# A change to a kernel

A Trainium2 kernel in Tile for eight cores. Each change is traced through the code before it is run; then its result is given, and at the end why.

## The inputs

From the reference program:

~~~python
kernel_name = 'mk_conv_seq_d1_conv_nhwc256_r4_6969c6'
~~~

The reference program's inputs, by name, type and shape, before any split over the cores:

~~~text
x: bfloat16 [16, 56, 56, 64]
L0_conv_mask_h: bfloat16 [8, 56, 56]
L0_conv_mask_w: bfloat16 [8, 56, 56]
L0_conv_pos_w: bfloat16 [3, 3, 1, 64]
L0_conv_pos_b: bfloat16 [64]
L0_conv_ln1_g: bfloat16 [64]
L0_conv_ln1_b: bfloat16 [64]
L0_conv_q_w: bfloat16 [64, 64]
L0_conv_q_b: bfloat16 [64]
L0_conv_k_w: bfloat16 [64, 64]
L0_conv_k_b: bfloat16 [64]
L0_conv_v_w: bfloat16 [64, 64]
L0_conv_v_b: bfloat16 [64]
L0_conv_lepe_w: bfloat16 [5, 5, 1, 64]
L0_conv_lepe_b: bfloat16 [64]
L0_conv_out_w: bfloat16 [64, 64]
L0_conv_out_b: bfloat16 [64]
L0_conv_ln2_g: bfloat16 [64]
L0_conv_ln2_b: bfloat16 [64]
L0_conv_fc1_w: bfloat16 [64, 256]
L0_conv_fc1_b: bfloat16 [256]
L0_conv_fc2_w: bfloat16 [256, 64]
L0_conv_fc2_b: bfloat16 [64]
~~~

## The kernel

This version passes the check below. Lines that stand in the diff are not repeated here, as marked.

~~~python
from concourse import mybir, bass
from concourse.libnrt import PhysicalAddress, get_dma_mask_from_physical, logical_to_physical_core_id
from concourse.kernels.custom_comms.operand import DstId, remote_transfer
AF = mybir.ActivationFunctionType
ALU = mybir.AluOpType
AX = mybir.AxisListType
BF = mybir.dt.bfloat16
F32 = mybir.dt.float32
H = 56
NH = 8
CH = 8
NCH = 7
TOK = CH * H
EPS = 1e-6
SCALE = 8 ** -0.5
LN_SHIFT = 10.0
RANKS = 8
def to_rank0(node_id_4, logical):
    phys = lambda lg: logical_to_physical_core_id(lg, node_id_4, trn_type="TRN2")
    me = logical % RANKS
    dst = phys(logical - me)
    masks = [get_dma_mask_from_physical(phys(logical - me + r), dst) for r in range(RANKS)]
    return me, dst, masks[me], sum(bin(m).count("1") for m in masks)
def input_shard_spec():
    return {"x": (("core_a", "core_b", "hbm"), None, None, None)}
def kernel(tc, ins, outs):
    nc = tc.nc
    g = lambda n: ins["L0_conv_" + n][tuple(slice(None) for _ in ins["L0_conv_" + n].shape)]
    out = outs[0]
    mm = nc.tensor.matmul
    V = nc.vector
    S = nc.scalar
    P_ = nc.gpsimd
    E_ = mybir.EngineType
    with (
        tc.sbuf_pool(name="cst", bufs=1) as cst,
        tc.sbuf_pool(name="big", bufs=1) as big,
# ... lines 38 to 44 stand in the diff
        xt = big.tile([112, 56, 64], BF, name="xt")
        xsrc = ins["x"][:, :, :, :].rearrange("b h w c -> (b h) w c")
        nc.sync.dma_start(out=xt[:, 0:28, :], in_=xsrc[:, 0:28, :])
        nc.sync.dma_start(out=xt[:, 28:56, :], in_=xsrc[:, 28:56, :])
        vrow = {}
        def ld(tile_, base, names, eng):
            r = 0
            for n in names:
                src = g(n)
                if n in ("pos_w", "lepe_w"):
                    src, cnt = src.rearrange("a b o c -> (a b o) c"), (9 if n == "pos_w" else 25)
                elif n == "fc1_b":
                    src, cnt = src.rearrange("(m f) -> m f", m=4), 4
                else:
                    src, cnt = src[None, :], 1
                eng.dma_start(out=tile_[r:r + cnt, 0, :], in_=src)
                vrow[n] = base + r
# ... lines 62 to 78 stand in the diff
                         pattern=[[-1, 128]], channel_multiplier=1)
        V.memset(mq[32:64], 0.0)
# ... lines 81 to 92 stand in the diff
            hv = hm[32 * k:32 * k + 32, :]
            P_.affine_select(out=hv, in_=hv, compare_op=ALU.is_ge, fill=0.0, base=0,
                             pattern=[[-8, 4]], channel_multiplier=1)
            P_.affine_select(out=hv, in_=hv, compare_op=ALU.is_ge, fill=0.0, base=7,
                             pattern=[[8, 4]], channel_multiplier=-1)
        attcm = tc.sbuf_pool(name="att", bufs=1)
        att = attcm.__enter__()
        kt = att.tile([128, 64, 64], BF, name="kt")
        qe = att.tile([128, 4, 56, 56], BF, name="qe")
# ... lines 102 to 108 stand in the diff
        for t in vp:
            for sl in (t[:, 0:2, :], t[:, 58:60, :], t[:, 2:58, 0:1], t[:, 2:58, 29:30]):
                P_.memset(sl, 0.0)
        P_.memset(kt[:, 0:56, 56:64], 0.0)
        P_.memset(kt[:, 56:64, :], 0.0)
        P_.memset(eq[:, :, :, 56:64], 0.0)
        P_.memset(vs[0][:].rearrange("p a b -> p (a b)").bitcast(F32), 0.0)
        P_.memset(dwl[:].rearrange("p a b c d -> p (a b c d)").bitcast(F32), 0.0)
# ... lines 117 to 129 stand in the diff
            V.tensor_copy(tile_[:, 1, :], tile_[:, 0, :])
            pv = msp.tile([128, 48], F32, name="pv", tag="ms")
            mm(pv[:, 0:n], lhsT=tile_[:], rhs=ident[0:n, 0:n], start=True, stop=True)
            V.tensor_copy(vec[:, base:base + n], pv[:, 0:n])
            V.tensor_copy(vecb[:, base:base + n], pv[:, 0:n])
        for t in xp:
            for sl in (t[:, 0:1, :], t[:, 57:58, :], t[:, 1:57, 0:1], t[:, 1:57, 29:30]):
                V.memset(sl, 0.0)
        dwp = cst.tile([128, 2, 2, 3, 64], BF, name="dwp")
        V.memset(dwp[:].rearrange("p a b c d -> p (a b c d)").bitcast(F32), 0.0)
        avg = cst.tile([128, 128], BF, name="avg")
        V.memset(avg[:], 0.0)
        V.memset(avg[0:64, 0:64], 1.0 / 64)
        V.memset(avg[64:128, 64:128], 1.0 / 64)
        od = cst.tile([128, 2, 2, 2, 8], BF, name="od")
        V.memset(od[:], 0.0)
        for n2 in range(2):
            V.memset(od[0:64, n2, 0, n2, :], 1.0)
            V.memset(od[64:128, n2, 1, n2, :], 1.0)
        eps_t = cst.tile([128, 1], F32, name="eps_t")
        V.memset(eps_t[:], EPS)
        shift_t = cst.tile([128, 1], F32, name="shift_t")
# ... lines 152 to 162 stand in the diff
            V.tensor_copy(rid[64 * p:64 * p + 64, p, :], iid[64 * p:64 * p + 64, :])
        cen = cst.tile([128, 128], BF, name="cen")
        V.tensor_tensor(cen[:], ident[:], avg[:], ALU.subtract)
        id2 = cst.tile([64, 2, 64], BF, name="id2")
        V.tensor_copy(id2[:, 0, :], ident[0:64, 0:64])
        V.tensor_copy(id2[:, 1, :], ident[0:64, 0:64])
        identp = cst.tile([128, 4, 2, 16], BF, name="identp")
        V.tensor_copy(identp[:], ident[:].rearrange("p (i j r) -> p j i r", i=2, j=4))
        def diag(eng, dst, a, K, dx, base):
            hs = slice(64 * a, 64 * a + 64)
            src = vecb[hs, base:base + K * K].rearrange("p (y x) -> p y x", y=K)[:, :, dx:dx + 1]
            eng.tensor_tensor(dst, iid[hs].unsqueeze(1).to_broadcast([64, K, 64]),
                              src.to_broadcast([64, K, 64]), ALU.mult)
        warmup(14)
        vecprep(rows0, 10, 0)
        for p in range(2):
            for dx in range(3):
                wpos = p + dx - 1
                pair, a = wpos // 2, wpos % 2
# ... lines 182 to 198 stand in the diff
        fb = cst.tile([128, 8], F32, name="fb")
        def dense1():
            vecprep(rows1, 5, 10)
            pw = msp.tile([128, 192], F32, name="pw", tag="ms")
            mm(pw[:], lhsT=id2[:], rhs=w64[:], start=True, stop=True)
            V.tensor_copy(wraw[:, 0:3, :], pw[:].rearrange("p (a b) -> p a b", a=3))
            V.tensor_scalar(wgt[:, 0:3, :], wraw[:, 0:3, :], vc("ln1_g"), None, ALU.mult)
        def dense2():
            pwc = msp.tile([128, 3, 64], F32, name="pwc", tag="ms")
            mm(pwc[:], lhsT=cen[:], rhs=wgt[:, 0:3, :], start=True, stop=True)
            pb = msp.tile([128, 8], F32, name="pb", tag="ms")
            for i in range(2):
                hs = slice(64 * i, 64 * i + 64)
                for k in range(3):
                    mm(pb[hs, k:k + 1], lhsT=wraw[hs, k, :], rhs=vcb("ln1_b")[hs], start=True, stop=True)
            for i in range(2):
                hs = slice(64 * i, 64 * i + 64)
                V.tensor_copy(qbd[hs, hs], pwc[hs, 0, :])
                V.tensor_scalar(kbd[hs, hs], pwc[hs, 1, :], SCALE, None, ALU.mult)
            V.tensor_copy(vg[:], pwc[:, 2, :])
            V.tensor_tensor(fb[:, 0:3], pb[:, 0:3], vec[:, vrow["q_b"]:vrow["q_b"] + 3], ALU.add)
            V.tensor_scalar(fb[:, 1:2], fb[:, 1:2], SCALE, None, ALU.mult)
        mmax = cst.tile([128, 8], F32, name="mmax")
        msub = cst.tile([128, 8, 56], F32, name="msub")
        et = [cst.tile([128, 8, 56], BF, name=f"et{ax}") for ax in range(2)]
        def mask1():
            V.tensor_reduce(mmax[:], mq[:], axis=AX.X, op=ALU.max)
            V.tensor_tensor(msub[:], mq[:], mmax[:].unsqueeze(2).to_broadcast([128, 8, 56]), ALU.subtract)
            S.activation(eq[:, :, 0, 0:56], msub[:], AF.Exp)
            V.tensor_copy(eq[:, :, 1, 0:56], eq[:, :, 0, 0:56])
        def mask2(ax):
            pe_ = msp.tile([128, 8, 56], F32, name="pe", tag="ms")
            hs = slice(64 * ax, 64 * ax + 56)
# ... lines 232 to 243 stand in the diff
                    pair, a = wpos // 2, wpos % 2
                    diag(P_, dwl[64 * a:64 * a + 64, p, pair + 1], a, 5, dx, vrow["lepe_w"])
        def late1():
            pw = ptp.tile([128, 320], F32, name="pw", tag="pt")
            mm(pw[:], lhsT=id2[:], rhs=w64l[:], start=True, stop=True)
            V.tensor_copy(wraw[:, 3:8, :], pw[:].rearrange("p (a b) -> p a b", a=5))
            V.tensor_scalar(wgt[:, 3:7, :], wraw[:, 4:8, :], vc("ln2_g"), None, ALU.mult)
# ... lines 251 to 267 stand in the diff
            mm(po[:, 0:1], lhsT=obd[:], rhs=kvb[:], start=True, stop=True)
# ... lines 269 to 278 stand in the diff
        xh2 = big.tile([128, 56, 56], BF, name="xh2")
        st = {}
        def stats_c(src, key):
            pc = msp.tile([128, TOK], F32, name="pc", tag="ms")
            mm(pc[:], lhsT=cen[:], rhs=src, start=True, stop=True)
            sq = wk.tile([128, TOK], BF, name="sq", bufs=3)
            S.activation(sq[:], pc[:], AF.Square)
            st["sq", key] = sq
        def stats_v(key):
            pvv = msp.tile([128, TOK], F32, name="pvv", tag="ms")
            mm(pvv[:], lhsT=avg[:], rhs=st["sq", key][:], start=True, stop=True)
            lv = wk.tile([128, TOK], F32, name="lv")
            S.activation(lv[:], pvv[:], AF.Ln, bias=eps_t[:])
            rs = wk.tile([128, TOK], BF, name="rs", bufs=3)
            S.activation(rs[:], lv[:], AF.Exp, scale=-0.5)
            st["rs", key] = rs
        x1f = lambda c: x1[:, CH * c:CH * c + CH, :].rearrange("p h w -> p (h w)")
        def a_conv(c, p):
            r0 = CH * c
            if p == 0:
                st["px", c] = msp.tile([128, 2, CH, 28], F32, name="px", tag="ms")
            px = st["px", c]
            mats = []
            for s in range(2):
                pair = s - 1 if p == 0 else s
                for dy in range(3):
                    mats.append((dwp[:, p, s, dy, :], dy, pair))
            mats.append((rid[:, p, :], 1, 0))
            for k, (wt, dy, pair) in enumerate(mats):
                for i in range(2):
                    mm(px[64 * i:64 * i + 64, p], lhsT=wt,
                       rhs=xp[i][:, r0 + dy:r0 + dy + CH, 1 + pair:29 + pair],
                       start=(k == 0), stop=(k == len(mats) - 1))
        def a_x1(c):
            x1v = x1[:, CH * c:CH * c + CH, :].rearrange("p h (w a) -> p a h w", a=2)
            V.tensor_scalar(x1v, st["px", c][:], vc("pos_b"), None, ALU.add)
        def a_norm(c):
            xh = wk.tile([128, CH, 56], BF, name="xh")
            V.tensor_tensor(xh[:].rearrange("p h w -> p (h w)"), x1f(c), st["rs", c][:], ALU.mult)
            st["xh", c] = xh
# ... lines 319 to 332 stand in the diff
        def a_v(c):
            r0 = CH * c
            xh = st["xh", c]
            pv_ = msp.tile([128, CH, 64], F32, name="pv_", tag="ms")
            for rr in range(CH):
# ... lines 338 to 351 stand in the diff
                hs = slice(64 * i, 64 * i + 56)
                for n2 in range(2):
                    o_ = vst[hs, :, 128 * n2:128 * n2 + 128].rearrange("p r (j y) -> p r j y", j=4)
# ... lines 355 to 361 stand in the diff
                for hf in range(2):
                    for im in range(2):
                        ps_ = slice(64 * im + 32 * hf, 64 * im + 32 * hf + 32)
                        if ax == 0:
                            lhsT, rhs = kt[ps_, r, :], qe[ps_, :, r, :]
                        else:
                            lhsT, rhs = kt[ps_, :, r], qe[ps_, :, :, r]
                        mm(lg[64 * im:64 * im + 64, hf, 224 * rr:224 * rr + 224], lhsT=lhsT, rhs=rhs,
# ... lines 370 to 391 stand in the diff
            S.activation(ls[:], nd[:, 1], AF.Ln, scale=float(2.718281828459045 ** -LN_SHIFT))
            rr_ = wk.tile([128, 4, 56], F32, name="rr")
# ... lines 394 to 412 stand in the diff
                            yield "step"
        filler = lepe_steps()
        def fill(n):
            for _ in range(n):
                if next(filler, "gap") == "gap":
                    return
        identv = ident[:].rearrange("p (j i r) -> p i j r", j=4, i=2)
        def h_v(c):
            pt = ptp.tile([128, CH, 64], F32, name="pt", tag="pt")
# ... lines 422 to 430 stand in the diff
        def t1a(c):
            w0 = CH * c
            pp_ = msp.tile([128, CH, 56], F32, name="pp_", tag="ms")
            mm(pp_[:], lhsT=operm[:], rhs=ot[:, w0:w0 + CH, :], start=True, stop=False)
            mm(pp_[:], lhsT=obd[:], rhs=lep[:, w0:w0 + CH, :], start=False, stop=True)
# ... lines 436 to 448 stand in the diff
                a_norm(c0)
            if ok(c2):
                a_conv(c2, 0)
            if ok(c0):
                a_qk(c0)
            if ok(c1):
                stats_v(c1)
            if ok(c2):
                a_conv(c2, 1)
            if ok(c0):
                a_qe(c0, (0, 1))
            if ok(c2):
                a_x1(c2)
# ... lines 462 to 529 stand in the diff
                t1d(t - 3)
            if 0 <= t - 1 < NCH:
                stats_c(x2f(t - 1), ("t", t - 1))
# ... lines 533 to 614 stand in the diff
~~~

## The check

Each version is built for the chip and then run in the instruction-level simulator with its race detector on. The run must end, and the outputs must be finite and agree with the reference within bounds. A version can fail by a data race, a semaphore race, a deadlock, NaN or inf, wrong values, a read of memory that it has not written, or a refusal by the build. The simulator fills memory that was never written with NaN and refuses most reads of bytes that still belong to an earlier tile. Tile gives a tile its slot at its first write; tiles of one tag take their slots in the order in which the code first writes them, while other ready work may be reordered; a deadlock over slots is found when the kernel is built. The race detector takes semaphore waits and drains, with what follows from them, as order. Queue order serves between TensorE's matmuls and transposes, except in the row-tile case below; on another engine it does not order a compute instruction's write after an earlier compute instruction's read, whatever the distance. It also counts as data races, when nothing orders them, two engines on one PSUM bank and 32-partition quadrant, reads included; two matmuls from different row tiles of one tiling mode into one bank and quadrant; and two Pool instructions in which different Q7 cores both read or both write the same 16 partitions, the cores being counted from each operand's start partition. A wait on an engine's compute instruction covers its earlier compute instructions. Most reads of SBUF or PSUM bytes last written under another tensor's name are refused, padding included.

## Change 1, to the kernel above

~~~diff
--- before.py
+++ after.py
@@ -38,7 +38,9 @@
         tc.sbuf_pool(name="wk", bufs=2) as wk,
         tc.sbuf_pool(name="pp", bufs=4) as ppool,
     ):
-        apcm = tc.psum_pool(name="ap", bufs=8)
+        lgcm = tc.psum_pool(name="lg", bufs=2)
+        lgp = lgcm.__enter__()
+        apcm = tc.psum_pool(name="ap", bufs=4)
         msp = apcm.__enter__()
         mansched = tc.manual_schedule(engines={E_.PE, E_.Activation, E_.DVE})
         mansched.__enter__()
@@ -62,17 +64,14 @@
                 r += cnt
         rows0 = cst.tile([10, 2, 64], BF, name="rows0")
         rows1 = cst.tile([5, 2, 64], BF, name="rows1")
-        rows2 = cst.tile([33, 2, 64], BF, name="rows2")
+        rows2 = cst.tile([34, 2, 64], BF, name="rows2")
         w64 = cst.tile([64, 3, 64], BF, name="w64")
         w64l = cst.tile([64, 5, 64], BF, name="w64l")
         mq = cst.tile([128, 8, 56], BF, name="mq")
-        w2s = cst.tile([128, 4, 64], BF, name="w2s")
-        f2row = cst.tile([1, 64], BF, name="f2row")
+        w2s = cst.tile([128, 2, 64], BF, name="w2s")
         ld(rows0, 0, ["pos_w", "pos_b"], S)
         ld(rows1, 10, ["ln1_g", "ln1_b", "q_b", "k_b", "v_b"], S)
         S.preload_act_table_set("natural_log_exp_and_others")
-        for i, n in enumerate(["q_w", "k_w", "v_w"]):
-            nc.sync.dma_start(out=w64[:, i, :], in_=g(n)[:, :])
         ident = cst.tile([128, 128], BF, name="ident")
         V.memset(ident[:], 1.0)
         P_.affine_select(out=ident[:], in_=ident[:], compare_op=ALU.is_equal, fill=0.0, base=0,
@@ -81,12 +80,12 @@
         V.memset(mq[96:128], 0.0)
         nc.sync.dma_start(out=mq[0:56], in_=g("mask_w").rearrange("n q k -> q n k"))
         nc.sync.dma_start(out=mq[64:120], in_=g("mask_h").rearrange("n q k -> q n k"))
-        ld(rows2, 15, ["lepe_w", "lepe_b", "out_b", "ln2_g", "ln2_b", "fc1_b"], nc.sync)
+        for i, n in enumerate(["q_w", "k_w", "v_w"]):
+            nc.sync.dma_start(out=w64[:, i, :], in_=g(n)[:, :])
+        ld(rows2, 15, ["lepe_w", "lepe_b", "out_b", "ln2_g", "ln2_b", "fc1_b", "fc2_b"], nc.sync)
         nc.sync.dma_start(out=w64l[:, 0, :], in_=g("out_w")[:, :])
         nc.sync.dma_start(out=w64l[:, 1:5, :], in_=g("fc1_w").rearrange("c (m f) -> c m f", m=4))
-        for i in range(2):
-            nc.sync.dma_start(out=w2s[64 * i:64 * i + 64], in_=g("fc2_w").rearrange("(m f) c -> f m c", m=4))
-        nc.sync.dma_start(out=f2row[:], in_=g("fc2_b")[None, :])
+        nc.sync.dma_start(out=w2s[:], in_=g("fc2_w").rearrange("(m f) c -> f m c", m=2))
         hm = cst.tile([128, 4], F32, name="hm")
         P_.memset(hm[:], 1.0)
         for k in range(4):
@@ -102,7 +101,7 @@
         eq = cst.tile([128, 8, 2, 64], BF, name="eq")
         dwl = cst.tile([128, 2, 3, 5, 64], BF, name="dwl")
         obd = cst.tile([128, 128], BF, name="obd")
-        f1bd = cst.tile([128, 4, 128], BF, name="f1bd")
+        f1 = cst.tile([128, 2, 128], BF, name="f1")
         xp = [big.tile([128, 58, 30], BF, name=f"xp{i}") for i in range(2)]
         vp = [big.tile([128, 60, 30], BF, name=f"vp{i}") for i in range(2)]
         vs = [att.tile([128, CH, 272], BF, name=f"vs{i}") for i in range(NCH)]
@@ -117,13 +116,12 @@
         for t in vs[1:]:
             P_.memset(t[:].rearrange("p a b -> p (a b)").bitcast(F32), 0.0)
         P_.memset(obd[:], 0.0)
-        P_.memset(f1bd[:], 0.0)
         warm = msp.tile([128, 4, 128], F32, name="warm", tag="ms")
         def warmup(n):
             for k in range(n):
                 mm(warm[:, k % 4], lhsT=ident[:], rhs=ident[:], start=True, stop=True)
-        vec = cst.tile([128, 48], F32, name="vec")
-        vecb = cst.tile([128, 48], BF, name="vecb")
+        vec = cst.tile([128, 49], F32, name="vec")
+        vecb = cst.tile([128, 49], BF, name="vecb")
         vc = lambda n, k=0: vec[:, vrow[n] + k:vrow[n] + k + 1]
         vcb = lambda n, k=0: vecb[:, vrow[n] + k:vrow[n] + k + 1]
         def vecprep(tile_, n, base):
@@ -152,11 +150,9 @@
         V.memset(shift_t[:], -LN_SHIFT)
         qbd = cst.tile([128, 128], BF, name="qbd")
         kbd = cst.tile([128, 128], BF, name="kbd")
-        ones1 = cst.tile([1, 128], BF, name="ones1")
         rid = cst.tile([128, 2, 64], BF, name="rid")
         for t in (qbd, kbd, rid):
             V.memset(t[:], 0.0)
-        V.memset(ones1[:], 1.0)
         iid = cst.tile([128, 64], BF, name="iid")
         V.tensor_tensor(iid[:], ident[:, 0:64], ident[:, 64:128], ALU.add)
         for p in range(2):
@@ -182,17 +178,6 @@
                 s = pair + 1 if p == 0 else pair
                 diag(V, dwp[64 * a:64 * a + 64, p, s], a, 3, dx, vrow["pos_w"])
         warmup(16)
-        for q in range(7):
-            ps = msp.tile([128, 4, 2, 56], F32, name="ms", tag="ms")
-            for k in range(4):
-                w2 = 4 * q + k
-                mm(ps[:, k], lhsT=xt[:, 2 * w2:2 * w2 + 2, :], rhs=ident[0:112, 0:112], start=True, stop=True)
-            for i in range(2):
-                o_ = xp[i][:, 1:57, 1 + 4 * q:5 + 4 * q].rearrange("p h w -> p w h")
-                if i == 0:
-                    V.tensor_copy(o_, ps[:, :, i, :])
-                else:
-                    S.copy(o_, ps[:, :, i, :])
         wraw = cst.tile([128, 8, 64], BF, name="wraw")
         wgt = cst.tile([128, 7, 64], BF, name="wgt")
         vg = cst.tile([128, 64], BF, name="vg")
@@ -232,12 +217,27 @@
             for n in range(8):
                 mm(pe_[:, n], lhsT=eq[hs, n], rhs=ident[hs, hs], start=True, stop=True)
             V.tensor_copy(et[ax][:], pe_[:])
+        mask1()
+        for q in range(7):
+            ps = msp.tile([128, 4, 2, 56], F32, name="ms", tag="ms")
+            for k in range(4):
+                w2 = 4 * q + k
+                mm(ps[:, k], lhsT=xt[:, 2 * w2:2 * w2 + 2, :], rhs=ident[0:112, 0:112], start=True, stop=True)
+            for i in range(2):
+                o_ = xp[i][:, 1:57, 1 + 4 * q:5 + 4 * q].rearrange("p h w -> p w h")
+                if i == 0 and q < 4:
+                    V.tensor_copy(o_, ps[:, :, i, :])
+                else:
+                    S.copy(o_, ps[:, :, i, :])
+            if q == 3:
+                dense1()
+            if q == 6:
+                dense2()
         kvb = cst.tile([128, 1], BF, name="kvb")
         ob = cst.tile([128, 1], F32, name="ob")
         operm = cst.tile([128, 128], BF, name="operm")
-        f2b = cst.tile([128, 64], F32, name="f2b")
         def late0():
-            vecprep(rows2, 33, 15)
+            vecprep(rows2, 34, 15)
             for p in range(2):
                 for dx in range(5):
                     wpos = p + dx - 2
@@ -251,17 +251,19 @@
         def late2():
             pwc = ptp.tile([128, 4, 64], F32, name="pwc", tag="pt")
             mm(pwc[:], lhsT=cen[:], rhs=wgt[:, 3:7, :], start=True, stop=True)
+            V.tensor_copy(f1[:].rearrange("p m f -> p (m f)"), pwc[:].rearrange("p a b -> p (a b)"))
             for i in range(2):
                 hs = slice(64 * i, 64 * i + 64)
                 V.tensor_copy(obd[hs, hs], wraw[hs, 3, :])
-                V.tensor_copy(f1bd[hs, :, hs], pwc[hs])
         def late3():
-            pb = ptp.tile([128, 8], F32, name="pb", tag="pt")
-            for i in range(2):
-                hs = slice(64 * i, 64 * i + 64)
-                for k in range(4):
-                    mm(pb[hs, k:1 + k], lhsT=wraw[hs, 4 + k, :], rhs=vcb("ln2_b")[hs], start=True, stop=True)
-            V.tensor_tensor(fb[:, 3:7], pb[:, 0:4], vec[:, vrow["fc1_b"]:vrow["fc1_b"] + 4], ALU.add)
+            pb = ptp.tile([128, 2], F32, name="pb", tag="pt")
+            for m in range(2):
+                mm(pb[:, m:m + 1], lhsT=wraw[0:64, 4 + 2 * m:6 + 2 * m, :].rearrange("p a b -> p (a b)"),
+                   rhs=vcb("ln2_b")[0:64], start=True, stop=True)
+            r = vrow["fc1_b"]
+            for h in range(2):
+                hs = slice(64 * h, 64 * h + 64)
+                V.tensor_tensor(fb[hs, 3:5], pb[hs, :], vec[hs, r + h:r + h + 3:2], ALU.add)
             V.tensor_copy(kvb[:], fb[:, 2:3])
         def late4():
             po = ptp.tile([128, 132], F32, name="po", tag="pt")
@@ -269,10 +271,6 @@
             mm(po[:, 4:132], lhsT=identp[:], rhs=obd[:], start=True, stop=True)
             V.tensor_tensor(ob[:], po[:, 0:1], vc("out_b"), ALU.add)
             V.tensor_copy(operm[:], po[:, 4:132])
-        def late5():
-            pf = ptp.tile([128, 64], F32, name="pf", tag="pt")
-            mm(pf[:], lhsT=ones1[:], rhs=f2row[:], start=True, stop=True)
-            V.tensor_copy(f2b[:], pf[:])
         x1 = big.tile([128, 56, 56], BF, name="x1")
         vw = big.tile([128, 56, 56], BF, name="vw")
         x2 = big.tile([128, 56, 56], BF, name="x2")
@@ -319,14 +317,14 @@
         def a_qk(c):
             r0 = CH * c
             xhf = st["xh", c][:].rearrange("p h w -> p (h w)")
-            pq = msp.tile([128, TOK], F32, name="pq", tag="ms")
-            mm(pq[:], lhsT=qbd[:], rhs=xhf, start=True, stop=True)
+            lg = lgp.tile([128, 2, 512], F32, name="lg")
+            pq, pk = lg[:, 0, 0:TOK], lg[:, 1, 0:TOK]
+            mm(pq, lhsT=qbd[:], rhs=xhf, start=True, stop=True)
             qb_ = wk.tile([128, CH, 56], BF, name="qb")
-            V.tensor_scalar(qb_[:].rearrange("p h w -> p (h w)"), pq[:], fb[:, 0:1], None, ALU.add)
+            V.tensor_scalar(qb_[:].rearrange("p h w -> p (h w)"), pq, fb[:, 0:1], None, ALU.add)
             st["qb", c] = qb_
-            pk = msp.tile([128, CH, 56], F32, name="pk", tag="ms")
-            mm(pk[:], lhsT=kbd[:], rhs=xhf, start=True, stop=True)
-            S.activation(kt[:, r0:r0 + CH, 0:56], pk[:], AF.Identity, bias=fb[:, 1:2])
+            mm(pk, lhsT=kbd[:], rhs=xhf, start=True, stop=True)
+            V.tensor_scalar(kt[:, r0:r0 + CH, 0:56], pk.rearrange("p (h w) -> p h w", h=CH), fb[:, 1:2], None, ALU.add)
         def a_qe(c, ns):
             for n in ns:
                 V.tensor_scalar(qe[:, n, CH * c:CH * c + CH, :], st["qb", c][:], hm[:, n:n + 1], None, ALU.mult)
@@ -338,14 +336,14 @@
                 for i in range(2):
                     hs = slice(64 * i, 64 * i + 64)
                     mm(pv_[64 * i:64 * i + 56, rr], lhsT=xh[hs, rr, :], rhs=vg[hs, :], start=True, stop=True)
-            pvps = []
+            pvp = msp.tile([128, 2, CH, 28], F32, name="pvp", tag="ms")
             for i in range(2):
                 hs = slice(64 * i, 64 * i + 64)
-                pvp = msp.tile([128, CH, 28], F32, name="pvp", tag="ms")
                 for a in range(2):
-                    mm(pvp[64 * a:64 * a + 64], lhsT=vg[hs, :],
+                    mm(pvp[64 * a:64 * a + 64, i], lhsT=vg[hs, :],
                        rhs=xh[hs].rearrange("p h (w a) -> p a h w", a=2)[:, a], start=True, stop=True)
-                S.activation(vp[i][:, 2 + r0:2 + r0 + CH, 1:29], pvp[:], AF.Identity, bias=fb[:, 2:3])
+            for i in range(2):
+                S.activation(vp[i][:, 2 + r0:2 + r0 + CH, 1:29], pvp[:, i], AF.Identity, bias=fb[:, 2:3])
             vevac(vs[c], pv_, S.copy)
         def vevac(vst, pv_, copy):
             for i in range(2):
@@ -355,7 +353,7 @@
                     o_ = o_[:, :, :, 16 * i + 8 * n2:16 * i + 8 * n2 + 8]
                     i_ = pv_[hs].rearrange("p r (j a d) -> p r j a d", j=4, a=2)[:, :, :, n2]
                     copy(o_, i_)
-        def logits(ax, r0):
+        def logits(ax, r0, p2, pr):
             lg = lgp.tile([128, 2, 512], F32, name="lg")
             for rr in range(2):
                 r = r0 + rr
@@ -370,22 +368,20 @@
                            start=True, stop=True)
             p1 = ppool.tile([128, 2, 448], BF, name="p1", bufs=2)
             S.activation(p1[:], lg[:, :, 0:448], AF.Exp)
-            p2 = ppool.tile([128, 2, 2, 224], BF, name="p2", bufs=6)
             e = et[ax][:].rearrange("p (a n) q -> p a (n q)", a=2).unsqueeze(2).to_broadcast([128, 2, 2, 224])
-            V.tensor_tensor(p2[:], p1[:].rearrange("p a (r x) -> p a r x", r=2), e, ALU.mult)
-            return p2
-        def av(p2, vst, row, nd, pr):
-            for rr in range(2):
+            V.tensor_tensor(p2[:, :, 2 * pr:2 * pr + 2, :], p1[:].rearrange("p a (r x) -> p a r x", r=2), e, ALU.mult)
+        def av(p2, vst, row, nd):
+            for rr in range(4):
                 for n2 in range(2):
                     for j in range(4):
                         x0 = 56 * (2 * (j % 2) + n2)
-                        mm(nd[32 * j:32 * j + 32, 0, 2 * pr + rr, :],
+                        mm(nd[32 * j:32 * j + 32, 0, rr, :],
                            lhsT=vst[:, row + rr, 128 * n2 + 32 * j:128 * n2 + 32 * j + 32],
                            rhs=p2[:, j // 2, rr, x0:x0 + 56], start=(n2 == 0), stop=(n2 == 1))
             for n2 in range(2):
                 for j in range(4):
                     x0 = 56 * (2 * (j % 2) + n2)
-                    mm(nd[32 * j:32 * j + 32, 1, 2 * pr:2 * pr + 2, :], lhsT=od[:, n2],
+                    mm(nd[32 * j:32 * j + 32, 1, :, :], lhsT=od[:, n2],
                        rhs=p2[:, j // 2, :, x0:x0 + 56], start=(n2 == 0), stop=(n2 == 1))
         def normalize(nd, dst):
             ls = wk.tile([128, 4, 56], F32, name="ls")
@@ -394,19 +390,19 @@
             S.activation(rr_[:], ls[:], AF.Exp, scale=-1.0, bias=shift_t[:])
             V.tensor_tensor(dst, nd[:, 0], rr_[:], ALU.mult)
         def lepe_steps():
-            for c in range(NCH):
-                pl = plp.tile([128, 2, 56, 4], F32, name="pl")
+            for c in range(4):
                 for p in range(2):
+                    pl = plp.tile([128, 56, 7], F32, name="pl")
                     for k in range(15):
                         s, dy = divmod(k, 5)
                         for i in range(2):
                             for b in range(2):
-                                mm(pl[64 * i + 32 * b:64 * i + 32 * b + 32, p],
+                                mm(pl[64 * i + 32 * b:64 * i + 32 * b + 32],
                                    lhsT=dwl[:, p, s, dy, 32 * b:32 * b + 32],
-                                   rhs=vp[i][:, dy:dy + 56, s + 4 * c:s + 4 * c + 4],
+                                   rhs=vp[i][:, dy:dy + 56, s + 7 * c:s + 7 * c + 7],
                                    start=(k == 0), stop=(k == 14))
-                        if p == 1 and k == 14:
-                            V.tensor_scalar(lep[:, CH * c:CH * c + CH, :].rearrange("p (w a) h -> p a h w", a=2),
+                        if k == 14:
+                            V.tensor_scalar(lep[:, 14 * c + p:14 * c + 14:2, :].rearrange("p w h -> p h w"),
                                             pl[:], vc("lepe_b"), None, ALU.add)
                             yield "gap"
                         else:
@@ -422,9 +418,7 @@
             for k in range(CH):
                 w = CH * c + k
                 for i in range(2):
-                    for b, n in ((0, 32), (1, 24)):
-                        o0 = 64 * i + 32 * b
-                        mm(pt[o0:o0 + n, k], lhsT=vw[:, w, 32 * b:32 * b + n], rhs=identv[:, i], start=True, stop=True)
+                    mm(pt[64 * i:64 * i + 56, k], lhsT=vw[:, w, :], rhs=identv[:, i], start=True, stop=True)
             vevac(vs[c], pt, V.tensor_copy)
         ot = big.tile([128, 56, 56], BF, name="ot")
         x2f = lambda c: x2[:, CH * c:CH * c + CH, :].rearrange("p w h -> p (w h)")
@@ -436,13 +430,11 @@
             V.scalar_tensor_tensor(x2[:, w0:w0 + CH, :], pp_[:], ob[:, 0:1],
                                    x1[:, :, w0:w0 + CH].rearrange("p h w -> p w h"), ALU.add, ALU.add)
         def t1d(c):
-            V.tensor_tensor(xh2[:, CH * c:CH * c + CH, :].rearrange("p w h -> p (w h)"), x2f(c), st["rs", "t", c][:], ALU.mult)
+            V.tensor_tensor(xh2[:, CH * c:CH * c + CH, :].rearrange("p w h -> p (w h)"), x2f(c), st["rs", ("t", c)][:], ALU.mult)
         lep = big.tile([128, 56, 56], BF, name="lep")
         for t in range(NCH + 2):
             c2, c1, c0 = t, t - 1, t - 2
             ok = lambda c: 0 <= c < NCH
-            if t == 1:
-                dense2()
             if ok(c1):
                 stats_c(x1f(c1), c1)
             if ok(c0):
@@ -462,68 +454,52 @@
             if ok(c0):
                 a_v(c0)
                 a_qe(c0, (2, 3))
-            if t == 0:
-                dense1()
-            if t == 1:
-                mask1()
             if t in (2, 3):
                 mask2(t - 2)
             if t == 4:
                 late0()
         apcm.__exit__(None, None, None)
-        lgcm = tc.psum_pool(name="lg", bufs=2, reuse_waits="tile")
-        lgp = lgcm.__enter__()
         ndcm = tc.psum_pool(name="nd", bufs=2, reuse_waits="tile")
         ndp = ndcm.__enter__()
         plcm = tc.psum_pool(name="pl", bufs=1, reuse_waits="tile")
         plp = plcm.__enter__()
         ptcm = tc.psum_pool(name="pt", bufs=1, reuse_waits="tile")
         ptp = ptcm.__enter__()
-        late = [late1, late2, late3, late4, late5]
-        NP = 4 * NCH
-        p2s, nds = {}, {}
-        def do_av(n):
-            ax, m = divmod(n, NP)
-            c, pr = divmod(m, 4)
-            if pr % 2 == 0:
-                nds[n] = ndp.tile([128, 2, 4, 56], F32, name="nd")
-            nd = nds[n - pr % 2]
-            av(p2s.pop(n), vs[c], 2 * pr, nd, pr % 2)
-            if pr % 2 == 1:
-                if ax == 0:
-                    h0 = CH * c + 4 * (pr // 2)
-                    dst = vw[:, :, h0:h0 + 4].rearrange("p w h -> p h w")
-                else:
-                    if pr == 1:
-                        st["ot", c] = ot[:, CH * c:CH * c + CH, :]
-                    dst = st["ot", c][:, 4 * (pr // 2):4 * (pr // 2) + 4, :]
-                normalize(nd, dst)
-        def stats_v_t(c):
-            st["sq", "t", c] = st["sq", ("t", c)]
-            stats_v(("t", c))
-            st["rs", "t", c] = st["rs", ("t", c)]
-        done = 0
-        for n in range(2 * NP + 12):
-            if n < 2 * NP:
-                ax, m = divmod(n, NP)
-                p2s[n] = logits(ax, CH * (m // 4) + 2 * (m % 4))
-            lag = 2 if done < NP else 4
-            if done < 2 * NP and done + lag <= n:
-                if done == NP:
+        lates = [late1, late2, late3, late4]
+        NG = 2 * NCH
+        p2s = {}
+        def do_av(g):
+            ax, m = divmod(g, NG)
+            c, half = divmod(m, 2)
+            nd = ndp.tile([128, 2, 4, 56], F32, name="nd")
+            av(p2s.pop(g), vs[c], 4 * half, nd)
+            x0 = CH * c + 4 * half
+            normalize(nd, vw[:, :, x0:x0 + 4].rearrange("p w h -> p h w") if ax == 0 else ot[:, x0:x0 + 4, :])
+        for n in range(4 * NG + 5):
+            g, pr = divmod(n, 2)
+            if g < 2 * NG:
+                ax, m = divmod(g, NG)
+                if pr == 0:
+                    p2s[g] = ppool.tile([128, 2, 4, 224], BF, name="p2", bufs=4)
+                logits(ax, 4 * m + 2 * pr, p2s[g], pr)
+            if pr == 1:
+                if 1 <= g <= NG:
+                    do_av(g - 1)
+                if NG <= g - 2 < 2 * NG:
+                    do_av(g - 2)
+                if g == NG + 1:
                     h_v(0)
-                do_av(done)
-                if done >= NP and done % 4 == 1 and (done - NP) // 4 + 1 < NCH:
-                    h_v((done - NP) // 4 + 1)
-                done += 1
-            if n >= 2 and n % 2 == 0 and late:
-                late.pop(0)()
-            fill(4)
+            else:
+                if g % 2 == 1 and NG + 3 <= g < 2 * NG + 1:
+                    h_v((g - NG - 1) // 2)
+                if n >= 2 and lates:
+                    lates.pop(0)()
+                fill(5 if g < NG else 4)
         fill(1000)
         ptcm.__exit__(None, None, None)
         plcm.__exit__(None, None, None)
         ndcm.__exit__(None, None, None)
-        lgcm.__exit__(None, None, None)
-        t1cm = tc.psum_pool(name="t1", bufs=8, reuse_waits="tile")
+        t1cm = tc.psum_pool(name="t1", bufs=4, reuse_waits="tile")
         msp = t1cm.__enter__()
         for t in range(NCH + 3):
             if 0 <= t - 3 < NCH:
@@ -533,82 +509,72 @@
             if t < NCH:
                 t1a(t)
             if 0 <= t - 2 < NCH:
-                stats_v_t(t - 2)
+                stats_v(("t", t - 2))
         t1cm.__exit__(None, None, None)
-        lgcm = tc.psum_pool(name="lg2", bufs=2, reuse_waits="tile")
-        lgp = lgcm.__enter__()
-        ndcm = tc.psum_pool(name="nd2", bufs=3, reuse_waits="tile")
-        ndp = ndcm.__enter__()
+        prcm = tc.psum_pool(name="pr", bufs=2, reuse_waits="tile")
+        prp = prcm.__enter__()
         mansched.__exit__(None, None, None)
         attcm.__exit__(None, None, None)
         latecm = tc.sbuf_pool(name="late", bufs=1, reuse_waits="tile")
         late = latecm.__enter__()
-        res = late.tile([128, 56, 64], BF, name="res")
-        GW = 2 * TOK + 16
-        gls = []
-        for i in range(2):
-            t = late.tile([128, 4, GW], BF, name=f"gl{i}")
-            V.memset(t[:, :, 2 * TOK:], 0.0)
-            gls.append(t)
-        ev = [late.tile([128, RANKS, 64 * CH * len(u)], BF, name=f"ev{i}") for i, u in enumerate(((0, 1), (2, 3), (4, 5), (6,)))]
-        outv = out[:, :, :, :].rearrange("(r b) h w c -> b h r (w c)", b=2)
-        units = [(0, 1), (2, 3), (4, 5), (6,)]
-        def fc1(u, m):
-            gl = gls[u % 2]
-            lg = lgp.tile([128, 2, 512], F32, name="lg")
-            k = len(units[u])
-            for i, c in enumerate(units[u]):
-                mm(lg[:, i, 0:TOK].rearrange("p (w h) -> p w h", w=CH), lhsT=f1bd[:, m, :],
-                   rhs=xh2[:, CH * c:CH * c + CH, :], start=True, stop=True)
-            S.activation(gl[:, m, 0:k * TOK].rearrange("p (a x) -> p a x", a=k), lg[:, 0:k, 0:TOK], AF.Gelu,
-                         bias=fb[:, 3 + m:4 + m])
-        def fc2(u, q):
-            gl = gls[u % 2]
-            i, hf = divmod(q, 2)
-            if i >= len(units[u]):
-                return
-            c = units[u][i]
-            w0 = CH * c
-            if hf == 0:
-                st["pr", c] = ndp.tile([128, CH, 64], F32, name="nd")
-            pr = st["pr", c]
-            for k in range(4 * hf, 4 * hf + 4):
-                for m in range(5):
-                    for im in range(2):
-                        hs = slice(64 * im, 64 * im + 64)
-                        if m < 4:
-                            o0 = i * TOK + k * 56
-                            mm(pr[64 * im:64 * im + 64, k], lhsT=gl[hs, m, o0:o0 + 64], rhs=w2s[hs, m, :],
-                               start=(m == 0), stop=False)
-                        else:
-                            mm(pr[64 * im:64 * im + 56, k], lhsT=x2[hs, w0 + k, :], rhs=ident[hs, hs],
-                               start=False, stop=True)
-            if hf == 1:
-                V.tensor_tensor(res[:, w0:w0 + CH, :], pr[:], f2b[:].unsqueeze(1).to_broadcast([128, CH, 64]), ALU.add)
-        def send(cc, u):
-            n = 64 * CH * len(units[u])
-            x0 = 64 * CH * units[u][0]
-            src = res[:].rearrange("p w c -> p (w c)")[:, x0:x0 + n]
+        res = [late.tile([112, 2, 4, 64], BF, name=f"res{c}") for c in range(NCH)]
+        ev = [late.tile([112, RANKS, 512], BF, name=f"ev{c}") for c in range(NCH)]
+        outv = out[:, :, :, :].rearrange("b h w c -> h b (w c)")
+        def fc1(c):
+            gl = late.tile([128, 2, 2, TOK], BF, name="gl", bufs=2)
+            st["gl", c] = gl
+            for m in range(2):
+                lg = lgp.tile([128, 2, 512], F32, name="lg")
+                for i in range(2):
+                    hs = slice(64 * i, 64 * i + 64)
+                    mm(lg[:, i, 0:TOK], lhsT=f1[hs, m, :], rhs=xh2[hs, CH * c:CH * c + CH, :], start=True, stop=True)
+                S.activation(gl[:, m], lg[:, :, 0:TOK], AF.Gelu, bias=fb[:, 3 + m:4 + m])
+        def fc2(c):
+            gl = st["gl", c]
+            pr = prp.tile([128, 4, 2, 56], F32, name="pr")
+            perm = lambda ap: ap.rearrange("p (a k) h -> p k a h", a=2)
+            for m in range(3):
+                for i in range(2):
+                    o_ = pr[64 * i:64 * i + 64]
+                    if m < 2:
+                        mm(o_, lhsT=w2s[:, m, :], rhs=perm(gl[:, m, i, :].rearrange("p (w h) -> p w h", w=CH)),
+                           start=(m == 0), stop=False)
+                    else:
+                        mm(o_, lhsT=ident[:, 64 * i:64 * i + 64], rhs=perm(x2[:, CH * c:CH * c + CH, :]),
+                           start=False, stop=True)
+            rc = late.tile([128, 4, 2, 56], BF, name="rc", bufs=2)
+            V.tensor_scalar(rc[:], pr[:], vc("fc2_b"), None, ALU.add)
+            st["rc", c] = rc
+        def fin(c):
+            rc = st["rc", c]
+            pT = prp.tile([128, 4, 128], F32, name="pT")
+            for k in range(4):
+                mm(pT[0:112, k], lhsT=rc[:, k].rearrange("p a h -> p (a h)"), rhs=ident[:], start=True, stop=True)
+            V.tensor_copy(res[c][:].rearrange("p b k c -> p k b c"), pT[0:112].rearrange("p k (b c) -> p k b c", b=2))
+        def send(cc, c):
             for arm in tc.SwitchCoreId([E_.Pool, E_.SP], n=256):
                 me, dst, mask, total = to_rank0(arm.node_id_4 & 1, arm.logical % 128)
                 pa = PhysicalAddress.from_phys(dst)
                 cc.remote_dma_fused([remote_transfer(
                     dst_ids=[DstId(rid=arm.pa.rid, pnc=pa.pnc)], dma_engine_mask=mask,
-                    remote_sem=cc.sems[u].sem, src=src, dst=ev[u][:, me, :])])
+                    remote_sem=cc.sems[c].sem, src=res[c][:].rearrange("p b k c -> p (b k c)"), dst=ev[c][:, me, :])])
                 if me == 0:
-                    cc.wait_inc(cc.sems[u], total, acquire=[ev[u][:]])
-                    for i in range(2):
-                        nc.sync.dma_start(out=outv[i, :, :, x0:x0 + n], in_=ev[u][64 * i:64 * i + 56])
-        with tc.collective(replica_groups=[list(range(RANKS))], shared_outs=[t[:] for t in ev], sems=len(units)) as cc:
-            for u in range(len(units) + 1):
+                    cc.wait_inc(cc.sems[c], total, acquire=[ev[c][:]])
+                    for a in range(2):
+                        x0 = 64 * (CH * c + 4 * a)
+                        nc.sync.dma_start(out=outv[:, :, x0:x0 + 256],
+                                          in_=ev[c][56 * a:56 * a + 56].rearrange("p r (b x) -> p (r b) x", b=2))
+        with tc.collective(replica_groups=[list(range(RANKS))], shared_outs=[t[:] for t in ev], sems=NCH) as cc:
+            for c in range(NCH + 2):
                 with tc.manual_schedule(engines={E_.PE, E_.Activation, E_.DVE}):
-                    for m in range(4):
-                        if u < len(units):
-                            fc1(u, m)
-                        if u > 0:
-                            fc2(u - 1, m)
-                if u > 0:
-                    send(cc, u - 1)
+                    if c < NCH:
+                        fc1(c)
+                    if 0 <= c - 2:
+                        fin(c - 2)
+                    if 0 <= c - 1 < NCH:
+                        fc2(c - 1)
+                if c >= 2:
+                    send(cc, c - 2)
         latecm.__exit__(None, None, None)
-        ndcm.__exit__(None, None, None)
+        prcm.__exit__(None, None, None)
         lgcm.__exit__(None, None, None)
~~~

### Trace

1. Hunks in diff order.
   - PSUM pools: `lg` (2 bufs) opened first, `ap` cut from 8 to 4.
   - Weights: `rows2` 34 rows with `fc2_b`, `w2s` `[128, 2, 64]`, `f2row` gone, `w64` loads moved.
   - `f1` replaces `f1bd` and its memset; `vec`/`vecb` grow to 49; `ones1` and `f2b` go.
   - The transpose loop over q moves after `mask1()`, with `dense1`/`dense2` inside.
   - `late2`, `late3` rewritten; `late5` gone.
   - `a_qk` uses two banks of an `lg` tile; `kt` is evacuated on DVE.
   - `a_v` uses one `pvp` `[128, 2, CH, 28]`.
   - `logits`/`av` work on four-row `p2`; `lepe_steps` on seven columns; `h_v` issues one matmul per half.
   - The main loop goes by group g; `t1` has 4 bufs.
   - The tail: `fc1`, `fc2`, `fin`, seven `res`/`ev` tiles and seven sems.

2. Banks. `lg` is 2 × 2 KiB × 2 bufs = 4 banks, and `ap` holds 4. After `ap`, `nd` 2 + `pl` 1 + `pt` 1 = 4. `t1` is 4. `pr` has tags `pr` (1792 B) and `pT` (2048 B), 2 bufs each = 4. Each phase totals 8, which fits.

3. Do four `ms` slots deadlock in phase A? At a middle trip the first writes go `pc`, `px`, `pvv`, `pv_`, `pvp`. `pvp` takes the slot of `pc`, whose reader, the Square, precedes it. The next `pc` can take the slot of `px`, read by `a_x1` earlier. In the prologue, `warm` is last written by `warmup(16)`, before the first `ps`. Every slot is released by earlier code on these lines.

4. Vector rows. 25+1+1+1+1+4+1 = 34 rows at base 15 end at column 48, so `fc2_b` is column 48 of 49. `pv[:, 0:34]` fits its 48 columns. `vecprep` duplicates the rows, so both halves of `vec` hold each vector.

5. Prologue order. `mask1()` reads `mq`, whose rows 32:64 and 96:128 are memset before the DMAs into 0:56 and 64:120. `dense1` at q=3 reads `w64` and `rows1`, loaded above; `dense2` at q=6 reads `wgt` and `wraw` from `dense1`. `a_qk(0)` comes at t=2, later.

6. `late2`/`late3` values. `f1` flattens four 64-wide blocks into two 128-wide ones. For m=1, `wraw[0:64, 6:8, :]` gives hidden units 128 to 255. The bias slice for h=1 is r+1 and r+3, that is block 2m+h. `w2s` from `"(m f) c -> f m c"` with m=2 uses the same split. All `pb` matmuls stand on rows 0:64, one row tile. This agrees.

7. `a_qk`. `pq` is bank 0 and `pk` bank 1 of one tile, both from K=128 matmuls. The DVE read of bank 0 can meet only the matmul into bank 1. No bank is shared.

8. `a_v`: do row tiles meet in one bank here? The lines are `pvp = msp.tile([128, 2, CH, 28], F32, ...)` and, for i and a, `mm(pvp[64 * a:64 * a + 64, i], lhsT=vg[hs, :], rhs=xh[hs]...[:, a], ...)` with `hs = slice(64 * i, 64 * i + 64)`. The tile is 2 × 8 × 28 × 4 = 1792 bytes, so both i halves lie in one 2 KiB bank: i=0 at bytes 0 to 895, i=1 at 896 to 1791.
   - i=0, a=0: operands at partitions 0:64, row tile 0; output partitions 0:64, quadrants 0 and 1.
   - i=0, a=1: row tile 0; quadrants 2 and 3.
   - i=1, a=0: operands at 64:128, row tile 64; quadrants 0 and 1, the same bank.
   - i=1, a=1: row tile 64; quadrants 2 and 3, the same bank.

   So the first and third matmuls, and the second and fourth, write one bank and quadrant from different row tiles of one tiling mode, at disjoint columns.

9. Does anything order them? In the old lines each i made its own `pvp`, hence its own bank. Here the only readers are the `S.activation` calls, moved after all four matmuls, so no evacuation stands between them. Operands `xh` and `vg` are the same tiles for both i, and the slot is taken at the first matmul, so the third needs no new wait on the first. The order left is the PE queue. The Trainium skill's page on PSUM says different row tiles may not access one bank at the same time, that software must synchronise them, and that such writes raise the collision error or give silently wrong sums. No semaphore wait on these lines does so. The suspicion stands.

10. Do neighbouring matmuls avoid this? `pv_` pairs row half i with output half i, so quadrants differ. `logits` gives each hf its own bank and each im its own quadrants. `fc1` sends i=0 and i=1 to separate banks of `lg`. `px`, `pl`, `pt`, `pp_`, `fc2` and `fin` use K=128. Only `pvp` crosses row tiles within a bank and quadrant.

11. Main loop. `do_av(13)` runs at g=14 and `h_v(0)` at g=15, after `vw` is complete. `h_v(6)` comes at g=27 and `do_av(26)` at g=28. The last, `do_av(27)`, is at n=59 of 61. At most three or so `p2` tiles are live of 4. `lepe_steps` at c=3, s=2 reads columns 23 to 29 of 30 and writes seven w positions, as `pl` has.

12. Tail. `perm` makes w = 4a + k; `fin` transposes `rc[:, k]` to `[112, 128]` with partition 56a + h; `res` holds (b, k, c). The output offset 64·(8c + 4a) with 256 elements per image matches, for c=0 through c=6. `late` needs 7168 + 57344 + 7168 + 1792 bytes, below the old tile set. The engine-mask arithmetic is unchanged.

13. Forecast. Slots, banks, bytes and indices close. The `pvp` matmuls are reached at t=2, on every schedule, and have only queue order between row tiles. A data race on that PSUM bank is expected first.

Verdict before the run: it fails with a data race (chance of passing: 5 in 100).

### Result

The version failed with a data race.

~~~text
concourse.bass_interp.WorkerRaceCondition: Worker process crashed during simulation: 1 (exit code 1), 2 (exit code 1), 3 (exit code 1), 4 (exit code 1), 5 (exit code 1), 6 (exit code 1), 7 (exit code 1), 8 (exit code 1)
Worker 1 raised bass_rust.PsumBankConflict: PSUM bank conflict (core 0): PE WRITE(pvp_519) and the earlier PE WRITE(pvp_519) both use PSUM bank 4, partitions 0-31, and nothing orders them: the earlier instruction is PE instruction #350 and engine PE is only synchronized with PE instructions through #284. PSUM collision: two Tensor Engine matmuls from different row tiles (stationary operands at SBUF partitions 0 and 64, tiling mode 64x64) write the same PSUM bank quadrant (partitions 0-63 and 0-63) without ordering. The PE array runs different row tiles of one tiling mode concurrently; on trn2  [cut]
Prior Instruction I-520 :  PE Matmult out=[dt.float32@pvp_519_set:[[448, 64], [1, 224]]] in=[dt.bfloat16@xh_456_set:[[448, 64], [2, 224]], dt.bfloat16@vg_289_set:[[64, 64], [1, 64]]] start_tensor_calc=True stop_tensor_calc=True tile_size=(64, 64) tile_position=(0, 0) ldweights=False  layer=timed_kernel
Current Instruction I-522 :  PE Matmult out=[dt.float32@pvp_519_set+224:[[448, 64], [1, 224]]] in=[dt.bfloat16@xh_456_set+28672:[[448, 64], [2, 224]], dt.bfloat16@vg_289_set+4096:[[64, 64], [1, 64]]] start_tensor_calc=True stop_tensor_calc=True tile_size=(64, 64) tile_position=(64, 0) ldweights=False  layer=timed_kernel
Prior Instruction Traceback:
File "kernel.py", line 455, in kernel
a_v(c0)
File "kernel.py", line 343, in a_v
mm(pvp[64 * a:64 * a + 64, i], lhsT=vg[hs, :],
~~~

## Trying a fix

Steps 8 and 9 found it: I-520 (row tile 0) and I-522 (row tile 64) both write `pvp_519`, bank 4, ordered only by the PE queue. The message is cut after these facts. Each i needs its own bank; four `ms` slots suffice, so `ap` stays at 4.

~~~diff
--- before.py
+++ after.py
@@ -337,12 +337,11 @@
                     hs = slice(64 * i, 64 * i + 64)
                     mm(pv_[64 * i:64 * i + 56, rr], lhsT=xh[hs, rr, :], rhs=vg[hs, :], start=True, stop=True)
-            pvp = msp.tile([128, 2, CH, 28], F32, name="pvp", tag="ms")
             for i in range(2):
                 hs = slice(64 * i, 64 * i + 64)
+                pvp = msp.tile([128, CH, 28], F32, name="pvp", tag="ms")
                 for a in range(2):
-                    mm(pvp[64 * a:64 * a + 64, i], lhsT=vg[hs, :],
+                    mm(pvp[64 * a:64 * a + 64], lhsT=vg[hs, :],
                        rhs=xh[hs].rearrange("p h (w a) -> p a h w", a=2)[:, a], start=True, stop=True)
-            for i in range(2):
-                S.activation(vp[i][:, 2 + r0:2 + r0 + CH, 1:29], pvp[:, i], AF.Identity, bias=fb[:, 2:3])
+                S.activation(vp[i][:, 2 + r0:2 + r0 + CH, 1:29], pvp[:], AF.Identity, bias=fb[:, 2:3])
             vevac(vs[c], pv_, S.copy)
         def vevac(vst, pv_, copy):
~~~

Two live tiles cannot share a bank, so row tiles 0 and 64 no longer meet. A middle trip now takes five `ms` tiles, then the second `pvp`, on four slots: it can reuse the bank of `px`, whose reader `a_x1` precedes `a_v`. Each later tile also finds a reader issued earlier, so no slot deadlock is expected. The main risk is a fault in the rewritten main loop or tail that the first one hid. Chance of passing: 75 in 100.

The patched version passed the check.

The run confirms that the fault is gone, and the check found no second one behind it; the patched version was not run on a chip. Separate banks cure it. Given up is the merged `pvp` tile, so the second `pvp` takes one more `ms` slot. "Each i needs its own bank" is too strong: with one tile, i=0's activation placed before i=1's matmuls would make PE wait, and so order the writes.

## Why change 1 failed

The deciding rule is in the Trainium skill's page on PSUM: different row tiles of one tiling mode may not write one bank and quadrant unsynchronised. Before the change each i made its own `pvp` tile, hence its own bank.

A chip would be harmed: that page gives a measured collision, error 1004 at four or more fp32 columns per matmul, and these write 224.

The trace in hindsight. The forecast before the first run was right. Step 8 decided it by placing both halves in one bank under two row tiles; step 9 removed the possible order.

A recount of the bytes in step 12 agrees: seven `res` tiles of 1024 bytes are 7168, seven `ev` tiles of 8192 are 57344, `gl` is 2 × 2 × 448 × 2 = 3584 bytes with two bufs, 7168, and `rc` is 896 × 2 = 1792. The sum is 73472 bytes.

Step 3 reasoned over a prologue and schedule. The failing version reached the simulator, which settles its slot doubt, since a deadlock over slots is found when the kernel is built. The patched version takes one more `ms` tile per trip and was built with the same four slots. Its run bears out the bias blocks of step 6 and the output layout of step 12.

To carry over. When separate PSUM tiles are merged into one, check whether the matmuls now sharing a bank and quadrant take operands from different row tiles of one tiling mode. There queue order does not serve: give each row tile its own bank, or have a wait between the writes.
